# A change to a kernel

A Trainium2 kernel in raw Bass. Each change is traced through the code before it is run; then its result is given, and at the end why.

## The inputs

The reference program's inputs, by name, type and shape:

~~~text
x: float32 [3125, 256]
src: int32 [50000]
dst: int32 [50000]
edge_attr_16: float32 [50000, 16]
edge_attr_3: float32 [50000, 3]
edge_attr_4: float32 [50000, 4]
L0_gnn_W_up0: float32 [64, 64]
L0_gnn_W_up1: float32 [64, 64]
L0_gnn_M1: float32 [16, 64]
L0_gnn_M2: float32 [64, 64]
L0_gnn_M3: float32 [64, 64]
L0_gnn_M4: float32 [64, 256]
L0_gnn_W_lin0: float32 [64, 64]
L0_gnn_W_lin1: float32 [64, 64]
L0_gnn_Wsc0: float32 [64, 64]
L0_gnn_Wsc1: float32 [64, 64]
L0_gnn_Wc0: float32 [64, 5]
L0_gnn_Wc1: float32 [64, 4]
L0_gnn_WB0: float32 [64, 64]
L0_gnn_WB1: float32 [64, 64]
L0_gnn_gamma0: float32 [64]
L0_gnn_beta0: float32 [64]
L0_gnn_gamma1: float32 [64]
L0_ffn_Wr: float32 [256, 8]
L0_ffn_br: float32 [8]
L0_ffn_W1: float32 [8, 256, 256]
L0_ffn_b1: float32 [8, 256]
L0_ffn_g1: float32 [8, 256]
L0_ffn_be1: float32 [8, 256]
L0_ffn_m1: float32 [8, 256]
L0_ffn_v1: float32 [8, 256]
L0_ffn_W2: float32 [8, 256, 256]
L0_ffn_b2: float32 [8, 256]
L0_ffn_g2: float32 [8, 256]
L0_ffn_be2: float32 [8, 256]
L0_ffn_m2: float32 [8, 256]
L0_ffn_v2: float32 [8, 256]
L0_ffn_Wo: float32 [8, 256, 256]
L0_ffn_bo: float32 [8, 256]
L1_gnn_lin_src_w0: float32 [64, 64]
L1_gnn_lin_src_w1: float32 [64, 64]
L1_gnn_lin_dst_w0: float32 [64, 64]
L1_gnn_lin_dst_w1: float32 [64, 64]
L1_gnn_tp1_w00: float32 [64, 64]
L1_gnn_tp1_w11: float32 [64, 64]
L1_gnn_tp1_w01: float32 [64, 64]
L1_gnn_tp1_w10: float32 [64, 64]
L1_gnn_tp2_w00: float32 [64, 64]
L1_gnn_tp2_w11: float32 [64, 64]
L1_gnn_tp2_w01: float32 [64, 64]
L1_gnn_tp2_w10: float32 [64, 64]
L1_gnn_lin_hidden_w0: float32 [64, 64]
L1_gnn_lin_hidden_w1: float32 [64, 64]
L1_gnn_lin_scalar_w: float32 [64, 64]
L1_ffn_Wg: float32 [256, 8]
L1_ffn_bg: float32 [8]
L1_ffn_bias: float32 [8]
L1_ffn_W1: float32 [8, 256, 512]
L1_ffn_b1: float32 [8, 512]
L1_ffn_W2: float32 [8, 512, 256]
L1_ffn_b2: float32 [8, 256]
~~~

## The kernel

This version passes the check below. Parts that the changes do not touch are left out, as marked.

~~~python
from contextlib import ExitStack
import numpy as np
import concourse.bass as bass
from concourse import mybir
F32 = mybir.dt.float32
I32 = mybir.dt.int32
U32 = mybir.dt.uint32
ALU = mybir.AluOpType
ACT = mybir.ActivationFunctionType
AX = mybir.AxisListType.X
N, D, C, E = 3125, 256, 64, 50000
P = 125
NT = N // P
CT = 5
CHUNKS = NT // CT
CN = CT * P
ET = E // P
GT = 4
# ... lines 19 to 21 left out
R, HID = 16, 64
UNROLL = 4
PASSES = (G - 4) // UNROLL
ACC_ROWS = 26 * 128
T2 = 448
NEXP = 8
H1 = 256
H2 = 512
SPLIT = (0, 375, 625)
LN_EPS, BN_EPS = 1e-5, 1e-3
# ... lines 32 to 37 stand in the diff
class Buffers:
    pass
def bc(ap, n, axis):
    v = ap.unsqueeze(axis)
    shape = list(v.shape)
    shape[axis] = n
    return v.broadcast_to(shape)
def linker(eng, sem):
    def link(ins):
        ins.then_inc(sem, 1)
        eng.wait_ge(sem, 1)
        eng.sem_inc(sem, -1)
    return link
def tell(eng, ins, own, *sems):
    ins.then_inc(own, 1)
    eng.wait_ge(own, 1)
    eng.sem_inc(own, -1)
    for s in sems:
        eng.sem_inc(s, 1)
class Signals:
    SHARED = {"dve_step", "act_step", "variance", "deviation", "h_ready", "turned", "hT_ready", "h_free",
              "gates_in_psum", "logits_ready", "exps_ready", "gates_ready", "gates_turned", "gates_T_ready",
              "bias_in_psum", "hidden_in_psum", "hidden_ready", "out_in_psum", "out_added"}
    def __init__(self, nc, ctx):
        self.nc, self.ctx, self.shared = nc, ctx, {}
    def get(self, phase, name):
        if name not in self.SHARED:
            return self.ctx.enter_context(self.nc.semaphore(f"{phase}_{name}"))
# ... lines 66 to 71 stand in the diff
    def sem(name):
        return S.signals.get("su", name)
    S.x = sb("x_nodes", [P, NT, D])
    S.ident = sb("ident", [128, 128])
    S.ones = sb("ones", [P, 128])
    S.src = sb("src_idx", [P, ET], I32)
    S.dst = sb("dst_idx", [P, ET], I32)
    S.dstf = sb("dst_float", [P, ET])
    S.put = sb("scatter_idx", [P, ET], I32)
    S.sh0 = sb("edge_sh", [P, ET, 4])
    S.shn = sb("edge_unit", [P, ET, 3])
    S.q = sb("edge_q", [P, ET])
    S.wh = sb("w_hidden", [128, C])
    S.wm = sb("w_main", [128, D])
    S.lsc = sb("w_scalar", [C, C])
# ... lines 87 to 92 stand in the diff
             for l in range(2)]
# ... lines 94 to 117 stand in the diff
            def _(act):
                act.wait_ge(s_nrm, 1)
                act.sem_inc(s_nrm, -1)
                nc.scalar.activation(nrm[:, :], nrm[:, :], ACT.Sqrt).then_inc(s_root, 1)
            @block.sync
# ... lines 123 to 135 stand in the diff
                link(nc.gpsimd.memset(S.ident[:, :], 0.0))
                link(nc.gpsimd.affine_select(out=S.ident[:, :], in_=S.ident[:, :], compare_op=ALU.not_equal, fill=1.0,
                                             base=0, pattern=[[-1, 128]], channel_multiplier=1))
                link(nc.gpsimd.memset(S.before[:, :], 1.0))
                link(nc.gpsimd.affine_select(out=S.before[:, :], in_=S.before[:, :], compare_op=ALU.is_gt, fill=0.0,
                                             base=0, pattern=[[-1, P]], channel_multiplier=1))
                nc.gpsimd.iota(dumpi[:, :], pattern=[[0, 1]], base=N, channel_multiplier=1).then_inc(s_iota, 1)
# ... lines 143 to 149 stand in the diff
                link(nc.vector.memset(WR[:, :, :], 0.0))
                dve.wait_ge(s_iota, 1)
                nc.vector.tensor_copy(S.dump[:, :], dumpi[:, :])
                dve.wait_ge(s_load, 16 * len(loads))
# ... lines 154 to 162 left out
                link(nc.vector.tensor_tensor(S.shn[:, :, :], ev[:, :, :], bc(nrm[:, :], 3, 2), ALU.mult))
# ... lines 164 to 167 left out
                for i, f in enumerate((k / SQ3, k, k, k)):
# ... lines 169 to 181 left out
                for h in range(2):
                    rows = slice(C * h, C * (h + 1))
                    nc.vector.tensor_scalar(S.wd[rows, 1, rows], pz[4][rows, 0:C], INV_TP, None, ALU.mult)
# ... lines 185 to 188 left out
            def _(pe):
                pe.wait_ge(s_load, 16 * len(loads))
# ... lines 191 to 194 left out
                nc.tensor.matmul(pz[1][:, 0:C], UT[:, 0:2, :].rearrange("p a b -> p (a b)"), F["lh0"], start=True, stop=True)
                nc.tensor.matmul(pz[2][0:C, 0:2 * C], F["lh0"], UT[:, 0:2, :].rearrange("p a b -> p (a b)"),
                                 start=True, stop=True)
                nc.tensor.matmul(pz[2][0:C, 2 * C:4 * C], F["lh1"], UT[:, 2:4, :].rearrange("p a b -> p (a b)"),
                                 start=True, stop=True).then_inc(s_pe, 1)
                pe.wait_ge(s_cp, 2)
                hT = WT[:, 0:2, :].rearrange("p a b -> p (a b)")
                def pair(i):
                    return WR[:, i:i + 2, :].rearrange("p a b -> p (a b)")
                nc.tensor.matmul(pz[3][:, 0:C], hT, F["t00"], start=True, stop=False)
                nc.tensor.matmul(pz[3][:, 0:C], pair(0), F["t11"], start=False, stop=True)
                nc.tensor.matmul(pz[3][:, C:2 * C], hT, F["t01"], start=True, stop=False)
                nc.tensor.matmul(pz[3][:, C:2 * C], pair(2), F["t10"], start=False, stop=True)
                nc.tensor.matmul(pz[3][:, 2 * C:3 * C], pair(4), F["t11"], start=True, stop=True)
                nc.tensor.matmul(pz[5][:, 0:C], hT, S.lsc[:, :], start=True, stop=True)
                nc.tensor.matmul(pz[4][:, 0:C], WDD[:, :, :].rearrange("p a b -> p (a b)"), F["t10"],
                                 start=True, stop=True).then_inc(s_pe, 1)
def statistics(nc, link, x, st):
    for j in range(CT):
        ins = nc.vector.bn_stats(st[:, j, 0:6], x[:, j, :])
    link(ins)
    for j in range(CT):
        ins = nc.vector.bn_aggr(st[:, j, 6:8], st[:, j, 0:6])
# ... lines 218 to 222 left out
        ins = nc.vector.tensor_scalar(h[:, j, :], x[:, j, :], st[:, j, 6:7], st[:, j, 8:9], ALU.subtract, ALU.mult)
    return ins
def normalise(nc, dve, link, x, h, st, s_var, s_std):
    statistics(nc, link, x, st).then_inc(s_var, 1)
    dve.wait_ge(s_std, 1)
    dve.sem_inc(s_std, -1)
    return normed(nc, link, x, h, st)
def root(nc, act, st, s_var, s_std):
    act.wait_ge(s_var, 1)
    act.sem_inc(s_var, -1)
    nc.scalar.activation(st[:, :, 8:9], st[:, :, 8:9], ACT.Sqrt).then_inc(s_std, 1)
def turn(nc, h, ident, pst):
    for i in range(2 * CT):
        j, k = i // 2, i % 2
        ins = nc.tensor.transpose(pst[:, i // 4, (i % 4) * P:(i % 4 + 1) * P], h[:, j, k * 128:(k + 1) * 128],
                                  ident[0:P, 0:P])
    return ins
def turned(nc, pst, hT):
    for i in range(3):
        n = min(4, 2 * CT - 4 * i) // 2
        o = hT[:, :, 2 * i * P:(2 * i + n) * P].rearrange("p k (j e) -> p j k e", j=n)
        ins = nc.scalar.copy(o, pst[:, i, 0:2 * n * P].rearrange("p (j k e) -> p j k e", j=n, k=2))
    return ins
def linear(nc, hT, w0, w1, pso):
    for j in range(CT):
        for k, w in enumerate((w0, w1)):
            o = (j % 2) * 256 + k * 128
            ins = nc.tensor.matmul(pso[:, j // 2, o:o + 128], hT[:, k, j * P:(j + 1) * P], w, start=True, stop=True)
    return ins
def banks(pso, b):
    n = min(2, CT - 2 * b)
    return pso[:, b, 0:256 * n].rearrange("p (n d) -> p n d", d=256), slice(2 * b, 2 * b + n)
def first_nodes(nc, ctx, I, S):
    def sem(name):
        return S.signals.get("fn", name)
    with ExitStack() as loc:
        def tb(name, shape, dt=F32):
# ... lines 260 to 280 stand in the diff
                    sp.sem_inc(s_upc, -1)
# ... lines 282 to 291 stand in the diff
                    dve.sem_inc(s_hfree, -1)
# ... lines 293 to 333 stand in the diff
        self.slot = c % 2
        self.use = it * (UNROLL // 2) + (c // 2 + 1)
        self.deep = c % UNROLL
        self.deep_use = it + (c // UNROLL + 1)
def edge_buffers(nc, loc, S, name):
    def tb(n, shape, dt=F32):
        return loc.enter_context(nc.sbuf_tensor(f"{name}_{n}", shape, dt))
    def sem(n):
        return S.signals.get(name, n)
# ... lines 343 to 345 left out
    B.row = [tb(f"dst_row{s}", [128, GE], I32) for s in range(2)]
# ... lines 347 to 366 left out
def edge_pool(nc, pool, B, table, got, acc):
    def gather(e):
# ... lines 369 to 372 left out
        for j in range(GT):
            pool.indirect_dma_start(got(e.deep, j), None, table,
                                    bass.IndirectOffsetOnAxis(B.take_i[e.deep][:, j:j + 1], 0)).then_inc(B.got[e.deep], 16)
    def scatter(e, before):
        if before is not None:
            pool.wait_ge(B.put[before.slot], 16 * GT * before.use)
# ... lines 379 to 384 left out
        for j in range(GT):
            pool.indirect_dma_start(acc[j], bass.IndirectOffsetOnAxis(B.put_i[e.slot][:, j:j + 1], 0),
                                    B.sum[e.slot][:, j, :], None, compute_op=ALU.add).then_inc(B.put[e.slot], 16)
# ... lines 388 to 401 left out
def load_row(sp, I, B, e):
    sp.wait_ge(B.row_free, 1)
    sp.sem_inc(B.row_free, -1)
    sp.dma_start(B.row[e.slot][:, :], I["dst_row"][:, bass.ds(e.g * GE, GE)].broadcast_to([128, GE])).then_inc(
        B.row_in[e.slot], 16)
def make_same(nc, dve, S, B, e):
    dve.wait_ge(B.msg_free, 1)
    dve.sem_inc(B.msg_free, -1)
    dve.wait_ge(B.row_in[e.slot], 16 * e.use)
# ... lines 411 to 414 left out
def target(nc, dve, S, B, e):
    dve.wait_ge(B.put_free, 1)
    dve.sem_inc(B.put_free, -1)
    nc.vector.tensor_copy(B.put_i[e.slot][:, :], S.put[:, bass.ds(e.g * GT, GT)]).then_inc(B.put_ready, 1)
# ... lines 419 to 424 left out
        ins = nc.tensor.matmul(pss[:, j // 2, (j % 2) * D:(j % 2 + 1) * D], B.same[e.slot][:, j, :],
                               B.msg[e.slot][:, j, :], start=True, stop=True)
# ... lines 427 to 435 left out
        ins = nc.scalar.copy(B.sum[e.slot][:, 2 * b:2 * b + 2, :],
                             pss[:, b, :].rearrange("p (n d) -> p n d", d=D))
    tell(act, ins, B.own, B.sum_ready, B.sum_ps_free)
def first_edges(nc, ctx, I, S):
    with ExitStack() as loc:
        def tb(name, shape, dt=F32):
            return loc.enter_context(nc.sbuf_tensor(f"e1_{name}", shape, dt))
        def sem(n):
            return S.signals.get("e1", n)
# ... lines 445 to 464 left out
        s_w, rbf_in = sem("weights"), [sem(f"rbf_in{s}") for s in range(2)]
        rbf_free, s_m, s_r, s_wp, wp_free, w_ready, w_free = (sem(n) for n in (
            "rbf_free", "hidden_in_psum", "hidden_ready", "tpw_in_psum", "tpw_psum_free", "tpw_ready", "tpw_free"))
        s_link, s_zeroed = sem("dve_step"), sem("blocks_zeroed")
        repeat_ready, count_ready = sem("repeats_ready"), sem("counts_ready")
        def rbf_load(sp, e):
            sp.wait_ge(rbf_free, 1)
            sp.sem_inc(rbf_free, -1)
            sp.dma_start(rbf[e.slot][:, :], I["rbfT"][:, bass.ds(e.g * HE, HE)]).then_inc(rbf_in[e.slot], 16)
        with nc.Block() as block:
            @block.sync
            def _(sp):
                sp.wait_ge(s_zeroed, 1)
                for h in range(2):
                    for to, n in ((M1, "M1"), (M2, "M2"), (M3, "M3")):
                        k = to.shape[0] // 2
                        sp.dma_start(to[h * k:(h + 1) * k, h, :], I[n]).then_inc(s_w, 16)
                    sp.dma_start(M4[h * HID:(h + 1) * HID, :], I["M4"]).then_inc(s_w, 16)
# ... lines 483 to 491 left out
            def _(pe):
                pe.sem_inc(rbf_free, 2)
                pe.sem_inc(B.msg_free, 2)
                pe.wait_ge(s_w, 16 * 8)
                def mlp1(e):
                    pe.wait_ge(rbf_in[e.slot], 16 * e.use)
                    pe.sem_inc(B.passed, 1)
                    nc.tensor.matmul(ps_m[0][:, 0:HE], M1[:, :, :].rearrange("p a b -> p (a b)"), rbf[e.slot][:, :], start=True, stop=True).then_inc(s_m, 1)
# ... lines 500 to 503 left out
                def tpw(e):
# ... lines 505 to 508 left out
                    for j in range(GT):
                        half = slice(j // 2 * HID, (j // 2 + 1) * HID)
# ... lines 511 to 534 left out
            def _(act):
# ... lines 536 to 563 left out
                def sums(e):
                    sums_done(act, B)
                    sum_copy(nc, act, B, e, pss)
# ... lines 567 to 589 left out
            def _(dve):
# ... lines 591 to 594 left out
                dve.sem_inc(s_zeroed, 1)
# ... lines 596 to 600 left out
                def index(e):
                    nc.vector.tensor_copy(B.take_i[e.deep][:, :], S.src[:, bass.ds(e.g * GT, GT)]).then_inc(B.idx_ready, 1)
# ... lines 603 to 658 left out
def load_sums(sp, acc, to, s_in, c):
    for i in range(GT):
        rows = acc[i][0:N, :].rearrange("(p t) d -> p t d", t=NT)
        sp.dma_start(to[:, i, :, :], rows[:, bass.ds(c * CT, CT), :]).then_inc(s_in, 16)
def last_nodes(nc, ctx, I, S):
    def sem(name):
        return S.signals.get("ln", name)
    with ExitStack() as loc:
        def tb(name, shape, dt=F32):
            return loc.enter_context(nc.sbuf_tensor("ln_" + name, shape, dt))
        room = tb("acc", [P, 2 * GT * CT, D])
        a4 = [room[:, i * GT * CT:(i + 1) * GT * CT, :].rearrange("p (g t) d -> p g t d", t=CT) for i in range(2)]
        big = room[:, 0:NT, :]
        h = tb("sum", [P, CT, D])
        hT = [tb(f"hT{i}", [128, 2, CN]) for i in range(2)]
        A, Bm, sq = tb("A", [P, CT, D]), tb("B", [P, CT, D]), tb("sq", [P, CT, 3, C])
        vv, a2, t1, t2, t3 = (tb(n, [P, CT, C]) for n in ("vv", "a2", "t1", "t2", "t3"))
        bd = tb("bd", [128, 4, 128])
# ... lines 677 to 679 left out
        fac, gam = S.fac, S.gam
        pst = loc.enter_context(nc.psum_tensor("ln_pst", [128, 3, 512], F32))
        pso = loc.enter_context(nc.psum_tensor("ln_pso", [P, 3, 512], F32))
        pstat = loc.enter_context(nc.psum_tensor("ln_pstat", [128, 2, 512], F32))
        s_in = [sem(f"acc_in{i}") for i in range(2)]
        (s_bz, s_w, s_a4free, s_h, s_t, s_hT, s_A, s_Ac, s_B, s_t2, s_o, s_od, s_link, s_st, s_sq, s_var, s_std, s_cent,
         s_pass) = (sem(n) for n in (
             "bd_zero", "weights", "acc_free", "sum_ready", "turned", "hT_ready", "A_in_psum", "A_ready", "B_ready",
             "B_turned", "out_in_psum", "out_used", "dve_step", "stat_in_psum", "squares_ready", "variance", "deviation",
             "centred", "dma_waits_passed"))
        s_sqv, s_all = sem("vector_squares_ready"), sem("all_added")
# ... lines 691 to 696 stand in the diff
                sp.sem_inc(s_bz, -1)
# ... lines 698 to 728 stand in the diff
                    dve.sem_inc(s_Ac, -1)
                    A0, A1 = A[:, :, 0:C], A[:, :, C:D].rearrange("p t (k c) -> p t k c", k=3)
                    TT(a2[:, :, :], A0, A0, ALU.mult)
                    link(TT(sq[:, :, :, :], A1, A1, ALU.mult))
                    link(TT(vv[:, :, :], sq[:, :, 0, :], sq[:, :, 1, :], ALU.add))
                    TT(t1[:, :, :], A0, w(wc0, 3), ALU.mult)
                    link(TT(vv[:, :, :], vv[:, :, :], sq[:, :, 2, :], ALU.add))
                    TT(t2[:, :, :], vv[:, :, :], w(wc0, 4), ALU.mult)
                    TT(t3[:, :, :], vv[:, :, :], w(wc0, 2), ALU.mult)
                    link(TT(t1[:, :, :], t1[:, :, :], w(wc0, 1), ALU.add))
                    link(TT(t2[:, :, :], t2[:, :, :], w(wc0, 0), ALU.add))
                    TT(t1[:, :, :], t1[:, :, :], a2[:, :, :], ALU.mult)
                    link(TT(t2[:, :, :], t2[:, :, :], A0, ALU.mult))
                    link(TT(t1[:, :, :], t1[:, :, :], t2[:, :, :], ALU.add))
                    TT(Bm[:, :, 0:C], t1[:, :, :], t3[:, :, :], ALU.add)
                    TT(t2[:, :, :], A0, w(wc1, 1), ALU.mult)
                    TT(vv[:, :, :], vv[:, :, :], w(wc1, 3), ALU.mult)
                    link(TT(a2[:, :, :], a2[:, :, :], w(wc1, 2), ALU.mult))
                    TT(t2[:, :, :], t2[:, :, :], w(wc1, 0), ALU.add)
                    link(TT(a2[:, :, :], a2[:, :, :], vv[:, :, :], ALU.add))
                    link(TT(t2[:, :, :], t2[:, :, :], a2[:, :, :], ALU.add))
                    TT(Bm[:, :, C:D].rearrange("p t (k c) -> p t k c", k=3), A1, bc(t2[:, :, :], 3, 2), ALU.mult).then_inc(s_B, 1)
                def to_skip(c):
                    dve.wait_ge(s_o, 1)
                    dve.sem_inc(s_o, -1)
                    for b in range(3):
                        v, r = banks(pso, b)
                        k = S.skip[:, bass.ds(c * CT + r.start, r.stop - r.start), :]
# ... lines 757 to 767 stand in the diff
                dve.sem_inc(s_st, -1)
                link(TS(mu[:, :], pstat[0:P, 0, 0:C], 1.0 / N, None, ALU.mult))
                TT(S.skip[:, :, 0:C], S.skip[:, :, 0:C], bc(mu[:, :], NT, 1), ALU.subtract).then_inc(s_cent, 1)
                dve.wait_ge(s_st, 2)
                dve.sem_inc(s_st, -2)
                TS(fac[:, 0, :], pstat[0:P, 0, C:2 * C], 1.0 / N, None, ALU.mult)
                link(TS(fac[:, 1:4, :].rearrange("p a b -> p (a b)"), pstat[0:P, 1, 0:3 * C], 1.0 / N, None, ALU.mult))
                link(TT(fac[:, 1, :], fac[:, 1, :], fac[:, 2, :], ALU.add))
                link(TT(fac[:, 1, :], fac[:, 1, :], fac[:, 3, :], ALU.add))
                TS(var[:, 0, :], fac[:, 0, :], LN_EPS, None, ALU.add)
                TS(var[:, 1, :], fac[:, 1, :], 1.0 / 3.0, LN_EPS, ALU.mult, ALU.add).then_inc(s_var, 1)
                dve.wait_ge(s_std, 1)
                dve.sem_inc(s_std, -1)
                link(nc.vector.reciprocal(var[:, :, :], var[:, :, :]))
                TT(fac[:, 0, :], var[:, 0, :], gam[:, 0, :], ALU.mult)
                for k in range(3):
                    ins = TT(fac[:, k + 1, :], var[:, 1, :], gam[:, 2, :], ALU.mult)
                link(ins)
            @block.tensor
            def _(pe):
                def sums_turned():
                    pe.wait_ge(s_h, 1)
                    pe.sem_inc(s_h, -1)
                    turn(nc, h, S.ident, pst).then_inc(s_t, 1)
                    pe.wait_ge(s_hT, 1)
                    pe.sem_inc(s_hT, -1)
                def basis_out():
                    pe.wait_ge(s_B, 1)
                    pe.sem_inc(s_B, -1)
                    turn(nc, Bm, S.ident, pst).then_inc(s_t, 1)
                    pe.wait_ge(s_hT, 1)
                    pe.sem_inc(s_hT, -1)
                    linear(nc, hT[1], bd[:, 2, :], bd[:, 3, :], pso).then_inc(s_o, 1)
                pe.wait_ge(s_w, 16 * 11)
                sums_turned()
                linear(nc, hT[0], bd[:, 0, :], bd[:, 1, :], pso).then_inc(s_A, 1)
                with pe.Fori(0, CHUNKS - 1) as c:
# ... lines 805 to 808 left out
                    linear(nc, hT[0], bd[:, 0, :], bd[:, 1, :], pso).then_inc(s_A, 1)
# ... lines 810 to 825 left out
            def _(act):
                def copy_turned(to):
                    act.wait_ge(s_t, 1)
                    act.sem_inc(s_t, -1)
                    turned(nc, pst, to).then_inc(s_hT, 1)
# ... lines 831 to 845 left out
                nc.scalar.activation(big[:, :, C:D], S.skip[:, :, C:D], ACT.Square).then_inc(s_sqv, 1)
                act.wait_ge(s_cent, 1)
                act.sem_inc(s_cent, -1)
                nc.scalar.activation(big[:, :, 0:C], S.skip[:, :, 0:C], ACT.Square).then_inc(s_sq, 1)
                act.wait_ge(s_var, 1)
                act.sem_inc(s_var, -1)
                nc.scalar.activation(var[:, :, :], var[:, :, :], ACT.Sqrt).then_inc(s_std, 1)
def mixture(nc, ctx, I, S, layer, out=None):
# ... lines 854 to 856 left out
    def sem(name):
        return S.signals.get(pre, name)
    with ExitStack() as loc:
        def tb(name, shape, dt=F32):
            return loc.enter_context(nc.sbuf_tensor(pre + name, shape, dt))
        h, st, hT = tb("h", [P, CT, D]), tb("st", [P, CT, 9]), tb("hT", [128, 2, CN])
        next_hT = tb("next_hT", [128, 2, CN])
        a4 = tb("acc", [P, GT, CT, D]) if layer else None
        hid1 = [tb(f"hid{i}", [128, hid, CN]) for i in range(2)]
# ... lines 866 to 871 left out
        wg = tb("weights", [P, NT, NEXP])
        wgn = tb("next_weights", [P, CT, NEXP])
        wT = tb("weights_T", [NEXP, CN])
        psh = loc.enter_context(nc.psum_tensor(pre + "psh", [128, 4, 512], F32))
        pso = loc.enter_context(nc.psum_tensor(pre + "pso", [P, 3, 512], F32))
        pst = loc.enter_context(nc.psum_tensor(pre + "pst", [128, 512], F32))
        psg = pst[0:P, 0:CT * NEXP]
        bn = tb("bn", [128, 5, 2, 16]) if layer == 0 else None
        b1 = None if layer == 0 else tb("b1", [128, 32])
        (s_w, s_in, s_free4, s_var, s_std, s_h, s_t, s_hT, s_g, s_lg, s_ex, s_wg, s_wt, s_wT, s_b, s_bd, s_m, s_ev, s_o, s_od,
         s_hTc, s_link, s_bnv, s_bns, s_aff, s_pass, s_iota, s_x, s_out) = (sem(n) for n in (
             "small_weights", "acc_in", "acc_free", "variance", "deviation", "h_ready", "turned", "hT_ready", "gates_in_psum",
             "logits_ready", "exps_ready", "gates_ready", "gates_turned", "gates_T_ready", "bias_in_psum", "bias_added",
             "hidden_in_psum", "hidden_ready", "out_in_psum", "out_added", "hT_moved", "dve_step", "bn_variance", "bn_deviation",
             "affine_ready", "dma_waits_passed", "iota", "x_ready", "stored"))
        smalls = [(wr[:, :, :], (I["Wr"] if layer == 0 else I["Wg"]).rearrange("(k p) e -> p k e", p=128)),
                  (bo[:, :], I["bo"] if layer == 0 else I["b2"])]
        if layer == 0:
            smalls += [(br[:, 0, :], I["br"].broadcast_to([P, NEXP])), (bn[:, :, :, :], I["bn"])]
        else:
            smalls += [(br[:, 0, :], I["bg"].broadcast_to([P, NEXP])), (br[:, 1, :], I["bias"].broadcast_to([P, NEXP])), (b1[:, :], I["b1"])]
        with nc.Block() as block:
            @block.sync
# ... lines 895 to 900 stand in the diff
                        sp.wait_ge(s_free4, 1)
                        sp.sem_inc(s_free4, -1)
                        load_sums(sp, S.acc[1], a4, s_in, c)
                    with sp.Fori(0, CHUNKS) as c:
                        sp.wait_ge(s_x, 1)
                        sp.sem_inc(s_x, -1)
                        sp.dma_start(rows[:, bass.ds(c * CT, CT), :], S.x[:, bass.ds(c * CT, CT), :]).then_inc(s_out, 16)
                    sp.wait_ge(s_out, 16 * CHUNKS)
# ... lines 909 to 912 left out
            def _(dve):
# ... lines 914 to 917 left out
                dve.wait_ge(s_w, 16 * len(smalls))
                if layer == 0:
# ... lines 920 to 932 left out
                def norm_begin(n):
                    x = S.x[:, bass.ds(n * CT, CT), :]
                    if layer == 0:
                        k = S.skip[:, bass.ds(n * CT, CT), :]
# ... lines 937 to 939 left out
                    if layer:
                        dve.wait_ge(s_in, 16 * GT * n + 16 * GT)
                        dve.sem_inc(s_pass, 1)
# ... lines 943 to 947 left out
                    statistics(nc, link, x, st).then_inc(s_var, 1)
                def norm_end(n):
                    dve.wait_ge(s_std, 1)
                    dve.sem_inc(s_std, -1)
                    normed(nc, link, S.x[:, bass.ds(n * CT, CT), :], h, st).then_inc(s_h, 1)
                def gates_begin(n):
# ... lines 954 to 956 left out
                    if layer == 0:
                        link(nc.vector.tensor_reduce(s1[:, :, 0], lg[:, :, :], AX, ALU.max))
                        TT(lg[:, :, :], lg[:, :, :], bc(s1[:, :, 0], NEXP, 2), ALU.subtract).then_inc(s_lg, 1)
# ... lines 960 to 987 left out
                def experts(c, ahead):
# ... lines 989 to 996 left out
                    for e in range(NEXP):
                        dve.wait_ge(s_o, 1)
                        dve.sem_inc(s_o, -1)
# ... lines 1000 to 1024 left out
            def _(act):
# ... lines 1026 to 1031 left out
                else:
                    act.wait_ge(s_w, 16 * len(smalls))
                def deviation():
                    root(nc, act, st, s_var, s_std)
                def turned_round(i):
                    act.wait_ge(s_t, 1)
                    act.sem_inc(s_t, -1)
                    n = min(4, 2 * CT - 4 * i) // 2
                    o = next_hT[:, :, 2 * i * P:(2 * i + n) * P].rearrange("p k (j e) -> p j k e", j=n)
                    nc.scalar.copy(o, pst[:, 0:2 * n * P].rearrange("p (j k e) -> p j k e", j=n, k=2)).then_inc(s_hT, 1)
                def exps():
# ... lines 1043 to 1048 left out
                    nc.scalar.copy(hT[:, :, :], next_hT[:, :, :]).then_inc(s_hTc, 1)
                def weights_round(i):
# ... lines 1051 to 1053 left out
                    nc.scalar.copy(wT[:, lo:hi], pst[0:NEXP, 0:hi - lo]).then_inc(s_wT, 1)
# ... lines 1055 to 1093 left out
            def _(pe):
                pe.wait_ge(s_w, 16 * len(smalls))
# ... lines 1096 to 1104 left out
                def output(w, e, src):
# ... lines 1106 to 1111 left out
                    ins.then_inc(s_o, 1)
                def turn_round(i):
# ... lines 1114 to 1122 left out
                    ins.then_inc(s_t, 1)
# ... lines 1124 to 1155 left out
                def experts(ahead):
# ... lines 1157 to 1183 left out
                    else:
                        for e in range(NEXP):
                            for m in range(hid):
# ... lines 1187 to 1189 left out
                                hidden(W[0], e, hT, m)
# ... lines 1191 to 1207 left out
                with pe.Fori(0, CHUNKS - 1) as c:
# ... lines 1209 to 1212 left out
def second_nodes(nc, ctx, I, S):
    def sem(name):
        return S.signals.get("sn", name)
# ... lines 1216 to 1222 stand in the diff
            "dve_step", "variance", "deviation", "h_ready", "turned", "hT_ready", "vectors_in_psum", "row_ready", "table",
            "row_free"))
        with nc.Block() as block:
# ... lines 1226 to 1254 stand in the diff
                        o = (j % 2) * 256
                        nc.tensor.matmul(pso[:, j // 2, o:o + C], hT[:, 0, j * P:(j + 1) * P], S.wd[:, 0, 0:C], start=True, stop=True)
# ... lines 1257 to 1275 stand in the diff
            return loc.enter_context(nc.sbuf_tensor(f"e2_{name}", shape, dt))
        def sem(n):
            return S.signals.get("e2", n)
        B = edge_buffers(nc, loc, S, "e2")
        got = [tb(f"got{s}", [P, GT, C + T2]) for s in range(UNROLL)]
# ... lines 1281 to 1288 left out
        p_t = loc.enter_context(nc.psum_tensor("e2_pt", [128, 512], F32))
        p_h = loc.enter_context(nc.psum_tensor("e2_ph", [C, 512], F32))
        p_c = loc.enter_context(nc.psum_tensor("e2_pc", [P, 2, 512], F32))
        pss = loc.enter_context(nc.psum_tensor("e2_pss", [P, 2, 512], F32))
# ... lines 1293 to 1296 left out
        with nc.Block() as block:
            @block.sync
            def _(sp):
                load_experts(nc, sp, S, 1)
                with sp.Fori(0, G // UNROLL) as it:
                    for c in range(UNROLL):
                        load_row(sp, I, B, Edge(it, c))
            @block.gpsimd
            def _(pool):
                edge_pool(nc, pool, B, S.table2, lambda s, j: got[s][:, j, C:C + T2], S.acc[1])
            @block.tensor
            def _(pe):
                pe.sem_inc(B.msg_free, 2)
                def turn_in(e):
                    pe.wait_ge(y_ready, 1)
                    pe.sem_inc(y_ready, -1)
                    for j in range(GT):
                        ins = nc.tensor.transpose(p_t[:, j * P:(j + 1) * P], got[e.deep][:, j, 0:128], S.ident[0:P, 0:P])
                    ins.then_inc(yx_ps, 1)
# ... lines 1316 to 1350 left out
            def _(act):
# ... lines 1352 to 1354 left out
                def yx_copy():
                    act.wait_ge(yx_ps, 1)
                    act.sem_inc(yx_ps, -1)
                    nc.scalar.copy(yx[:, :], p_t[:, 0:GE]).then_inc(yx_ready, 1)
# ... lines 1359 to 1413 left out
            def _(dve):
# ... lines 1415 to 1422 left out
                def index(e):
                    nc.vector.tensor_copy(B.take_i[e.deep][:, :], S.src[:, bass.ds(e.g * GT, GT)]).then_inc(B.idx_ready, 1)
# ... lines 1425 to 1489 left out
def expert_weights(nc, ctx, S, layer, shapes, arrays):
    S.mw[layer] = [ctx.enter_context(nc.sbuf_tensor(f"mw{layer}_{i}", s, F32)) for i, s in enumerate(shapes)]
    S.mw_loads[layer] = [(t[:, :, :, :].rearrange("p e k h -> p (e k) h"), a.rearrange("e (k p) h -> p (e k) h", p=128))
                         for t, a in zip(S.mw[layer], arrays)]
def load_experts(nc, sp, S, layer):
    for to, fr in S.mw_loads[layer]:
        sp.dma_start(to, fr).then_inc(S.s_mw[layer], 16)
def program(nc, I, out):
    S = State()
    with ExitStack() as ctx:
        S.signals = Signals(nc, ctx)
        for layer in range(2):
            S.s_mw[layer] = ctx.enter_context(nc.semaphore(f"experts{layer}_in"))
        S.mw_in = {0: [(S.s_mw[0], 48)], 1: [(S.s_mw[1], 32)]}
        setup(nc, ctx, I, S)
        with ExitStack() as experts:
            expert_weights(nc, experts, S, 0, [[128, NEXP, 2, H1]] * 3, [I["eW1"], I["eW2"], I["eWo"]])
            S.skip = experts.enter_context(nc.sbuf_tensor("skip", [P, NT, D], F32))
            S.fac = experts.enter_context(nc.sbuf_tensor("node_scale", [P, 4, C], F32))
            S.gam = experts.enter_context(nc.sbuf_tensor("gammas", [P, 3, C], F32))
# ... lines 1510 to 1518 left out
def planar(a, axis):
    a = np.moveaxis(np.asarray(a), axis, -1)
    v = a[..., C:].reshape(a.shape[:-1] + (C, 3))
    v = np.swapaxes(v, -1, -2).reshape(a.shape[:-1] + (3 * C,))
    return np.ascontiguousarray(np.moveaxis(np.concatenate([a[..., :C], v], axis=-1), -1, axis))
def kernel(**inputs):
    import concourse.bacc as bacc
    from concourse.bass_utils import run_bass_kernel_spmd as run
    a = {k: np.asarray(v) for k, v in inputs.items()}
    g0, g1, f0, f1 = "L0_gnn_", "L1_gnn_", "L0_ffn_", "L1_ffn_"
    def tiled(v):
        return np.swapaxes(v.reshape((ET, P) + v.shape[1:]), 0, 1)
# ... lines 1531 to 1533 left out
    arrays = {
# ... lines 1535 to 1539 left out
        "M4": np.concatenate([m4[:, 0], m4[:, 2], m4[:, 1], m4[:, 3]], axis=1),
        "Wup0": a[g0 + "W_up0"], "Wup1": a[g0 + "W_up1"], "Wsc0": a[g0 + "Wsc0"], "Wsc1": a[g0 + "Wsc1"],
        "Wlin0": a[g0 + "W_lin0"], "Wlin1": a[g0 + "W_lin1"], "WB0": a[g0 + "WB0"], "WB1": a[g0 + "WB1"],
        "Wc0r": a[g0 + "Wc0"].T.reshape(1, 5 * C), "Wc1r": a[g0 + "Wc1"].T.reshape(1, 4 * C),
        "gam": np.concatenate([a[g0 + "gamma0"], a[g0 + "beta0"], a[g0 + "gamma1"]]).reshape(1, 3 * C),
        "lsc": a[g1 + "lin_scalar_w"],
        "Wr": planar(a[f0 + "Wr"], 0), "br": a[f0 + "br"].reshape(1, NEXP), "bo": planar(a[f0 + "bo"], 1),
        "bn": np.stack([np.stack([columns(a[f0 + n + s]) for s in "12"], 1) for n in ("g", "b", "be", "m", "v")], 1),
        "eW1": planar(a[f0 + "W1"], 1), "eW2": a[f0 + "W2"], "eWo": planar(a[f0 + "Wo"], 2),
        "Wg": planar(a[f1 + "Wg"], 0), "bg": a[f1 + "bg"].reshape(1, NEXP), "bias": a[f1 + "bias"].reshape(1, NEXP),
        "fW1": planar(a[f1 + "W1"], 1), "b1": columns(a[f1 + "b1"]), "fW2": planar(a[f1 + "W2"], 2),
        "b2": planar(a[f1 + "b2"], 1),
    }
    fac = {"ls0T": a[g1 + "lin_src_w0"].T, "ls1T": a[g1 + "lin_src_w1"].T,
# ... lines 1554 to 1559 stand in the diff
        v = np.ascontiguousarray(v)
# ... lines 1561 to 1567 stand in the diff
    return np.concatenate([y[:, :C], np.swapaxes(y[:, C:].reshape(N, 3, C), 1, 2).reshape(N, 3 * C)], axis=1)
~~~

## The check

Each version is built for the chip and then run in the instruction-level simulator with its race detector on. The run must end, and the outputs must be finite and agree with the reference within bounds. A version can fail by a data race, a semaphore race, a deadlock, NaN or inf, wrong values, a read of memory that it has not written, or a refusal by the build. The simulator fills memory that was never written with NaN and refuses most reads of bytes that still belong to an earlier tile.

## Change 1, to the kernel above

~~~diff
--- before.py
+++ after.py
@@ -32,6 +32,7 @@
 SQ3 = float(np.sqrt(3.0))
 INV_TP = float(1.0 / np.sqrt(2 * C))
 INV_MUL = float(1.0 / np.sqrt(C))
+FACTORS = ("ls0T", "ls1T", "w00", "w11", "w01", "w10", "lh0", "lh1", "t00", "t11", "t01", "t10")
 class State:
     def __init__(self):
         self.mw, self.mw_loads, self.mw_in, self.s_mw = {}, {}, {}, {}
@@ -66,6 +67,9 @@
         if name not in self.shared:
             self.shared[name] = self.ctx.enter_context(self.nc.semaphore(name))
         return self.shared[name]
+def zero_sums(sp, S, layer):
+    for a in S.acc[layer]:
+        sp.dma_start(a.rearrange("(p t) d -> p t d", t=ACC_ROWS // 128), bc(S.zero[:, :], ACC_ROWS // 128, 1)).then_inc(S.zeroed, 16)
 def setup(nc, ctx, I, S):
     def sb(name, shape, dt=F32):
         return ctx.enter_context(nc.sbuf_tensor(name, shape, dt))
@@ -87,6 +91,8 @@
     S.wd = sb("w_vector", [128, 2, 128])
     S.before = sb("earlier_mask", [P, P])
     S.dump = sb("dump_row", [P, 1])
+    S.zero = sb("zero", [128, D])
+    S.x_in, S.zeroed = sem("x_in"), sem("su_acc_zeroed")
     S.table1 = nc.dram_tensor("table1", (N, D), F32, kind="Internal").ap()
     S.table2 = nc.dram_tensor("table2", (N, T2), F32, kind="Internal").ap()
     S.acc = [[nc.dram_tensor(f"acc{l}_{i}", (ACC_ROWS, D), F32, kind="Internal").ap() for i in range(GT)]
@@ -94,24 +100,22 @@
     with ExitStack() as loc:
         def tb(name, shape, dt=F32):
             return loc.enter_context(nc.sbuf_tensor(name, shape, dt))
-        zero = tb("zero", [128, 26, D])
         ev = tb("edge_vec", [P, ET, 3])
         sq = tb("edge_sq", [P, ET, 3])
         nrm = tb("edge_norm", [P, ET])
         dumpi = tb("dump_int", [P, 1], I32)
-        fac = tb("factors", [C, 20, C])
+        fac = tb("factors", [C, len(FACTORS), C])
         UT = tb("prod_T", [C, 4, C])
         WT = tb("full_T", [C, 4, C])
         WR = tb("scaled_T", [C, 6, C])
         WDD = tb("wd_twice", [C, 2, C])
         pz = [loc.enter_context(nc.psum_tensor(f"pz{i}", [128, 512], F32)) for i in range(8)]
-        s_load, s_zeroed, s_zero, s_out = sem("su_loaded"), sem("su_acc_zeroed"), sem("su_zero_ready"), sem("su_x")
+        s_load, s_zero = sem("su_loaded"), sem("su_zero_ready")
         s_iota, s_link, s_ulink, s_pe, s_cp = sem("su_iota"), sem("su_dve_step"), sem("su_pool_step"), sem("su_product"), sem("su_copied")
-        NAMES = ["ls0T", "ls1T", "w00", "w11", "w01", "w10", "lh0", "lh1", "t00", "t11", "t01", "t10"]
         loads = [(S.src[:, :], I["src_pt"]), (S.dst[:, :], I["dst_pt"]), (ev[:, :, :], I["ea3"]), (S.sh0[:, :, :], I["ea4"]),
                  (S.lsc[:, :], I["lsc"])]
-        loads += [(fac[:, i, :], I["fac_" + n]) for i, n in enumerate(NAMES)]
-        F = {n: fac[:, i, :] for i, n in enumerate(NAMES)}
+        loads += [(fac[:, 0:len(FACTORS), :], I["factors"])]
+        F = {n: fac[:, i, :] for i, n in enumerate(FACTORS)}
         s_nrm, s_root = sem("su_norm_sq"), sem("su_norm")
         with nc.Block() as block:
             @block.scalar
@@ -123,13 +127,9 @@
             def _(sp):
                 for to, fr in loads:
                     sp.dma_start(to, fr).then_inc(s_load, 16)
-                sp.dma_start(S.x[:, :, :], I["x"].rearrange("(p t) d -> p t d", t=NT)).then_inc(s_out, 16)
+                sp.dma_start(S.x[:, :, :], I["x"].rearrange("(p t) d -> p t d", t=NT)).then_inc(S.x_in, 16)
                 sp.wait_ge(s_zero, 1)
-                for l in range(2):
-                    for i in range(GT):
-                        sp.dma_start(S.acc[l][i].rearrange("(p t) d -> p t d", t=26), zero[:, :, :]).then_inc(s_zeroed, 16)
-                sp.wait_ge(s_zeroed, 16 * 2 * GT)
-                sp.wait_ge(s_out, 16)
+                zero_sums(sp, S, 0)
             @block.gpsimd
             def _(pool):
                 link = linker(pool, s_ulink)
@@ -143,7 +143,7 @@
             @block.vector
             def _(dve):
                 link = linker(dve, s_link)
-                nc.vector.memset(zero[:, :, :], 0.0).then_inc(s_zero, 1)
+                nc.vector.memset(S.zero[:, :], 0.0).then_inc(s_zero, 1)
                 nc.vector.memset(S.ones[:, :], 1.0)
                 nc.vector.memset(S.wm[0:C, 2 * C:3 * C], 0.0)
                 nc.vector.memset(S.wd[:, :, :], 0.0)
@@ -260,21 +260,22 @@
             return loc.enter_context(nc.sbuf_tensor(name, shape, dt))
         h, st, hT = tb("fn_h", [P, CT, D]), tb("fn_st", [P, CT, 9]), tb("fn_hT", [128, 2, CN])
         up = tb("fn_up", [P, CT, D])
-        bd = tb("fn_bd", [128, 4, 128])
+        bd = tb("fn_bd", [128, 2, 2, 128])
         pst = loc.enter_context(nc.psum_tensor("fn_pst", [128, 3, 512], F32))
-        pso = loc.enter_context(nc.psum_tensor("fn_pso", [P, 3, 512], F32))
+        pso = loc.enter_context(nc.psum_tensor("fn_pso", [P, CT, 512], F32))
         s_bz, s_w, s_link, s_h, s_t, s_hT = sem("bd_zero"), sem("weights"), sem("dve_step"), sem("h_ready"), sem("turned"), sem("hT_ready")
         s_hfree, s_own = sem("h_free"), sem("act_step")
         s_var, s_std = sem("variance"), sem("deviation")
-        s_up, s_upc, s_sc, s_scc, s_upd, s_upg = sem("up"), sem("up_copied"), sem("skip"), sem("skip_copied"), sem("table"), sem("table_ok")
+        s_o, s_oc, s_upc, s_upd, s_upg = sem("out_in_psum"), sem("out_copied"), sem("up_copied"), sem("table"), sem("table_ok")
         with nc.Block() as block:
             @block.sync
             def _(sp):
                 sp.wait_ge(s_bz, 1)
                 sp.sem_inc(s_bz, -1)
-                for i, (a, b) in enumerate(((I["Wup0"], I["Wup1"]), (I["Wup1"], I["Wup1"]), (I["Wsc0"], I["Wsc1"]), (I["Wsc1"], I["Wsc1"]))):
-                    sp.dma_start(bd[0:C, i, 0:C], a).then_inc(s_w, 16)
-                    sp.dma_start(bd[C:128, i, C:128], b).then_inc(s_w, 16)
+                for half, kinds in enumerate(((("Wup0", "Wup1"), ("Wsc0", "Wsc1")), (("Wup1", "Wup1"), ("Wsc1", "Wsc1")))):
+                    for i, (a, b) in enumerate(kinds):
+                        sp.dma_start(bd[0:C, half, i, 0:C], I[a]).then_inc(s_w, 16)
+                        sp.dma_start(bd[C:128, half, i, C:128], I[b]).then_inc(s_w, 16)
                 rows = S.table1.rearrange("(p t) d -> p t d", t=NT)
                 with sp.Fori(0, CHUNKS) as c:
                     sp.wait_ge(s_upc, 1)
@@ -282,10 +283,12 @@
                     sp.dma_start(rows[:, bass.ds(c * CT, CT), :], up[:, :, :]).then_inc(s_upd, 16)
                     sp.wait_ge(s_upd, 16 * c + 16)
                     sp.sem_inc(s_upg, 1)
+                sp.wait_ge(S.zeroed, 16 * GT)
             @block.vector
             def _(dve):
                 link = linker(dve, s_link)
-                nc.vector.memset(bd[:, :, :], 0.0).then_inc(s_bz, 1)
+                nc.vector.memset(bd[:, :, :, :], 0.0).then_inc(s_bz, 1)
+                dve.wait_ge(S.x_in, 16)
                 with dve.Fori(0, CHUNKS) as c:
                     normalise(nc, dve, link, S.x[:, bass.ds(c * CT, CT), :], h, st, s_var, s_std).then_inc(s_h, 1)
                     dve.wait_ge(s_hfree, 1)
@@ -293,41 +296,53 @@
             @block.tensor
             def _(pe):
                 pe.wait_ge(s_w, 16 * 8)
-                with pe.Fori(0, CHUNKS) as c:
+                def turn_in():
                     pe.wait_ge(s_h, 1)
                     pe.sem_inc(s_h, -1)
                     turn(nc, h, S.ident, pst).then_inc(s_t, 1)
+                def out():
                     pe.wait_ge(s_hT, 1)
                     pe.sem_inc(s_hT, -1)
-                    linear(nc, hT, bd[:, 0, :], bd[:, 1, :], pso).then_inc(s_up, 1)
-                    pe.wait_ge(s_scc, 1)
-                    pe.sem_inc(s_scc, -1)
-                    linear(nc, hT, bd[:, 2, :], bd[:, 3, :], pso).then_inc(s_sc, 1)
-                    pe.wait_ge(s_scc, 1)
-                    pe.sem_inc(s_scc, -1)
+                    pe.wait_ge(s_oc, 1)
+                    pe.sem_inc(s_oc, -1)
+                    for j in range(CT):
+                        for k in range(2):
+                            ins = nc.tensor.matmul(pso[:, j, k * 256:(k + 1) * 256], hT[:, k, j * P:(j + 1) * P],
+                                                   bd[:, k, :, :].rearrange("p a b -> p (a b)"), start=True, stop=True)
+                    ins.then_inc(s_o, 1)
+                pe.sem_inc(s_oc, 1)
+                turn_in()
+                with pe.Fori(0, CHUNKS - 1) as c:
+                    out()
+                    turn_in()
+                out()
             @block.scalar
             def _(act):
                 act.sem_inc(s_upg, 1)
-                with act.Fori(0, CHUNKS) as c:
-                    root(nc, act, st, s_var, s_std)
+                def turned_in():
                     act.wait_ge(s_t, 1)
                     act.sem_inc(s_t, -1)
                     act.sem_inc(s_hfree, 1)
                     turned(nc, pst, hT).then_inc(s_hT, 1)
-                    act.wait_ge(s_up, 1)
-                    act.sem_inc(s_up, -1)
+                def out(c):
+                    act.wait_ge(s_o, 1)
+                    act.sem_inc(s_o, -1)
                     act.wait_ge(s_upg, 1)
                     act.sem_inc(s_upg, -1)
-                    for b in range(3):
-                        v, r = banks(pso, b)
-                        ins = nc.scalar.copy(up[:, r, :], v)
-                    tell(act, ins, s_own, s_scc, s_upc)
-                    act.wait_ge(s_sc, 1)
-                    act.sem_inc(s_sc, -1)
-                    for b in range(3):
-                        v, r = banks(pso, b)
-                        ins = nc.scalar.copy(S.skip[:, bass.ds(c * CT + r.start, r.stop - r.start), :], v)
-                    ins.then_inc(s_scc, 1)
+                    v = pso[:, :, :].rearrange("p j (k i e) -> p j k i e", k=2, i=2)
+                    for j in range(CT):
+                        nc.scalar.copy(S.skip[:, bass.ds(c * CT + j, 1), :].rearrange("p a (k e) -> p (a k) e", k=2), v[:, j, :, 1, :])
+                        ins = nc.scalar.copy(up[:, j, :].rearrange("p (k e) -> p k e", k=2), v[:, j, :, 0, :])
+                    tell(act, ins, s_own, s_oc, s_upc)
+                root(nc, act, st, s_var, s_std)
+                turned_in()
+                with act.Fori(0, CHUNKS - 1) as c:
+                    root(nc, act, st, s_var, s_std)
+                    out(c)
+                    turned_in()
+                out(CHUNKS - 1)
+                act.wait_ge(s_oc, 1)
+                act.sem_inc(s_oc, -1)
 class Edge:
     def __init__(self, it, c):
         self.g = it * UNROLL + c
@@ -691,6 +706,8 @@
         with nc.Block() as block:
             @block.sync
             def _(sp):
+                load_sums(sp, S.acc[0], a4[0], s_in[0], 0)
+                load_sums(sp, S.acc[0], a4[1], s_in[1], 1)
                 for to, fr in ((wc0, I["Wc0r"]), (wc1, I["Wc1r"]), (gam, I["gam"])):
                     sp.dma_start(to[:, :, :].rearrange("p a b -> p (a b)"), fr.broadcast_to([P, fr.shape[1]])).then_inc(s_w, 16)
                 sp.wait_ge(s_bz, 1)
@@ -698,31 +715,27 @@
                 for i, (a, b) in enumerate(((I["Wlin0"], I["Wlin1"]), (I["Wlin1"], I["Wlin1"]), (I["WB0"], I["WB1"]), (I["WB1"], I["WB1"]))):
                     sp.dma_start(bd[0:C, i, 0:C], a).then_inc(s_w, 16)
                     sp.dma_start(bd[C:128, i, C:128], b).then_inc(s_w, 16)
-                def sums_in(c, slot):
+                for c in range(2, CHUNKS):
                     sp.wait_ge(s_a4free, 1)
                     sp.sem_inc(s_a4free, -1)
-                    load_sums(sp, S.acc[0], a4[slot], s_in[slot], c)
-                with sp.Fori(0, CHUNKS // 2) as it:
-                    for slot in range(2):
-                        sums_in(it * 2 + slot, slot)
-                sums_in(CHUNKS - 1, 0)
+                    load_sums(sp, S.acc[0], a4[c % 2], s_in[c % 2], c)
             @block.vector
             def _(dve):
                 link = linker(dve, s_link)
                 nc.vector.memset(bd[:, :, :], 0.0).then_inc(s_bz, 1)
-                dve.sem_inc(s_a4free, 2)
                 dve.wait_ge(s_w, 16 * 11)
                 TT, TS = nc.vector.tensor_tensor, nc.vector.tensor_scalar
                 def w(t, i):
                     return bc(t[:, i, :], CT, 1)
-                def sums(it, slot):
+                def sums(it, slot, freed=True):
                     a = a4[slot]
                     dve.wait_ge(s_in[slot], 16 * GT * it + 16 * GT)
                     dve.sem_inc(s_pass, 1)
                     TT(a[:, 0, :, :], a[:, 0, :, :], a[:, 1, :, :], ALU.add)
                     link(TT(a[:, 2, :, :], a[:, 2, :, :], a[:, 3, :, :], ALU.add))
                     link(TT(h[:, :, :], a[:, 0, :, :], a[:, 2, :, :], ALU.add))
-                    dve.sem_inc(s_a4free, 1)
+                    if freed:
+                        dve.sem_inc(s_a4free, 1)
                     dve.sem_inc(s_h, 1)
                 def basis():
                     dve.wait_ge(s_Ac, 1)
@@ -757,11 +770,15 @@
                         ins = TT(k, k, v, ALU.add)
                     ins.then_inc(s_od, 1)
                 sums(0, 0)
-                with dve.Fori(0, CHUNKS // 2) as it:
+                with dve.Fori(0, CHUNKS // 2 - 1) as it:
                     for slot in range(2):
                         basis()
                         sums(it + slot, 1 - slot)
                         to_skip(it * 2 + slot)
+                for c in range(CHUNKS - 3, CHUNKS - 1):
+                    basis()
+                    sums((c + 1) // 2, (c + 1) % 2, freed=False)
+                    to_skip(c)
                 basis()
                 to_skip(CHUNKS - 1)
                 dve.wait_ge(s_st, 1)
@@ -895,6 +912,9 @@
             def _(sp):
                 for to, fr in smalls:
                     sp.dma_start(to, fr).then_inc(s_w, 16)
+                if layer == 0:
+                    zero_sums(sp, S, 1)
+                    sp.wait_ge(S.zeroed, 16 * 2 * GT)
                 if layer:
                     rows = out.rearrange("(p t) d -> p t d", t=NT)
                     with sp.Fori(0, CHUNKS) as c:
@@ -1216,7 +1236,8 @@
     with ExitStack() as loc:
         def tb(name, shape, dt=F32):
             return loc.enter_context(nc.sbuf_tensor("sn_" + name, shape, dt))
-        row, st, hT = tb("row", [P, CT, T2]), tb("st", [P, CT, 9]), tb("hT", [128, 2, CN])
+        row = [tb(f"row{i}", [P, CT, T2]) for i in range(2)]
+        st, hT = tb("st", [P, CT, 9]), tb("hT", [128, 2, CN])
         pst = loc.enter_context(nc.psum_tensor("sn_pst", [128, 3, 512], F32))
         pso = loc.enter_context(nc.psum_tensor("sn_pso", [P, 3, 512], F32))
         s_link, s_var, s_std, s_h, s_t, s_hT, s_d, s_row, s_tab, s_rowfree = (sem(n) for n in (
@@ -1226,29 +1247,38 @@
             @block.sync
             def _(sp):
                 rows = S.table2.rearrange("(p t) d -> p t d", t=NT)
-                with sp.Fori(0, CHUNKS) as c:
+                def store(c, slot):
                     sp.wait_ge(s_row, 1)
                     sp.sem_inc(s_row, -1)
-                    sp.dma_start(rows[:, bass.ds(c * CT, CT), :], row[:, :, :]).then_inc(s_tab, 16)
+                    sp.dma_start(rows[:, bass.ds(c * CT, CT), :], row[slot][:, :, :]).then_inc(s_tab, 16)
                     sp.wait_ge(s_tab, 16 * c + 16)
                     sp.sem_inc(s_rowfree, 1)
+                with sp.Fori(0, CHUNKS // 2) as it:
+                    for slot in range(2):
+                        store(it * 2 + slot, slot)
+                store(CHUNKS - 1, 0)
             @block.vector
             def _(dve):
                 link = linker(dve, s_link)
-                dve.sem_inc(s_rowfree, 1)
-                with dve.Fori(0, CHUNKS) as c:
-                    x = S.x[:, bass.ds(c * CT, CT), :]
+                dve.sem_inc(s_rowfree, 2)
+                def norm(c, slot):
+                    x, h = S.x[:, bass.ds(c * CT, CT), :], row[slot][:, :, 0:D]
                     dve.wait_ge(s_rowfree, 1)
                     dve.sem_inc(s_rowfree, -1)
-                    link(normalise(nc, dve, link, x, row[:, :, 0:D], st, s_var, s_std))
+                    link(normalise(nc, dve, link, x, h, st, s_var, s_std))
                     dve.sem_inc(s_h, 1)
-                    link(nc.vector.tensor_tensor(x, x, row[:, :, 0:D], ALU.add))
+                    link(nc.vector.tensor_tensor(x, x, h, ALU.add))
+                with dve.Fori(0, CHUNKS // 2) as it:
+                    for slot in range(2):
+                        norm(it * 2 + slot, slot)
+                norm(CHUNKS - 1, 0)
             @block.tensor
             def _(pe):
-                with pe.Fori(0, CHUNKS) as c:
+                def turn_in(slot):
                     pe.wait_ge(s_h, 1)
                     pe.sem_inc(s_h, -1)
-                    turn(nc, row, S.ident, pst).then_inc(s_t, 1)
+                    turn(nc, row[slot], S.ident, pst).then_inc(s_t, 1)
+                def out():
                     pe.wait_ge(s_hT, 1)
                     pe.sem_inc(s_hT, -1)
                     for j in range(CT):
@@ -1257,19 +1287,33 @@
                         ins = nc.tensor.matmul(pso[:, j // 2, o + C:o + 3 * C], hT[:, 1, j * P:(j + 1) * P], S.wd[:, 1, :],
                                                start=True, stop=True)
                     ins.then_inc(s_d, 1)
+                turn_in(0)
+                with pe.Fori(0, CHUNKS // 2) as it:
+                    for slot in range(2):
+                        out()
+                        turn_in(1 - slot)
+                out()
             @block.scalar
             def _(act):
-                with act.Fori(0, CHUNKS) as c:
-                    root(nc, act, st, s_var, s_std)
+                def turned_in():
                     act.wait_ge(s_t, 1)
                     act.sem_inc(s_t, -1)
                     turned(nc, pst, hT).then_inc(s_hT, 1)
+                def out(slot):
                     act.wait_ge(s_d, 1)
                     act.sem_inc(s_d, -1)
                     for b in range(3):
                         v, r = banks(pso, b)
-                        ins = nc.scalar.copy(row[:, r, D:T2], v[:, :, 0:3 * C])
+                        ins = nc.scalar.copy(row[slot][:, r, D:T2], v[:, :, 0:3 * C])
                     ins.then_inc(s_row, 1)
+                root(nc, act, st, s_var, s_std)
+                turned_in()
+                with act.Fori(0, CHUNKS // 2) as it:
+                    for slot in range(2):
+                        root(nc, act, st, s_var, s_std)
+                        out(slot)
+                        turned_in()
+                out(0)
 def second_edges(nc, ctx, I, S):
     with ExitStack() as loc:
         def tb(name, shape, dt=F32):
@@ -1554,6 +1598,7 @@
            "w00": a[g1 + "tp1_w00"], "w11": a[g1 + "tp1_w11"], "w01": a[g1 + "tp1_w01"], "w10": a[g1 + "tp1_w10"],
            "lh0": a[g1 + "lin_hidden_w0"], "lh1": a[g1 + "lin_hidden_w1"],
            "t00": a[g1 + "tp2_w00"], "t11": a[g1 + "tp2_w11"], "t01": a[g1 + "tp2_w01"], "t10": a[g1 + "tp2_w10"]}
+    arrays["factors"] = np.stack([fac[n] for n in FACTORS], axis=1)
     nc = bacc.Bacc("TRN2", target_bir_lowering=False, num_devices=1)
     feed = {}
     def given(name, v):
@@ -1561,7 +1606,6 @@
         feed["in_" + name] = v
         return nc.dram_tensor("in_" + name, v.shape, mybir.dt.from_np(v.dtype), kind="ExternalInput").ap()
     I = {name: given(name, v) for name, v in arrays.items()}
-    I.update({"fac_" + name: given("fac_" + name, v) for name, v in fac.items()})
     out = nc.dram_tensor("out", (N, D), F32, kind="ExternalOutput").ap()
     program(nc, I, out)
     y = run(nc, [feed], core_ids=[0]).results[0]["out"]
~~~

### Trace

**Step 1. Hunks in order.**
- FACTORS replaces the local NAMES.
- `zero_sums` is new: DMAs from `S.zero` to `S.acc[layer]`, incrementing `S.zeroed`.
- `setup`: `S.zero` [128,256] persists; `S.x_in` and `S.zeroed` persist; the 26-row `zero` goes; `fac` shrinks from 20 slots to 12; one load replaces twelve; two waits on SP go.
- `first_nodes`: `bd` is [128,2,2,128], `pso` has 5 banks, up and skip share matmuls, and the loops are skewed.
- `last_nodes`: loads of chunks 0 and 1 come first, the loop is static, and `s_a4free` is recounted.
- `mixture` layer 0: SP zeroes `acc[1]` and waits.
- `second_nodes`: two `row` slots, skewed PE and ACT.
- Host: the stacked input `factors`.

**Step 2. Factor load.** Are shape and count consistent? `np.stack(..., axis=1)` over 12 arrays of 64x64 gives [64,12,64], and `fac[:, 0:len(FACTORS), :]` is [64,12,64]. The index order of `F` is FACTORS, the same order as the stack. `loads` is now 5+1 long, and the waiters use `16 * len(loads)`, which is 96. Whether an omitted line of `setup` uses slot 12 or above cannot be seen; every printed use goes through `F`, whose indices end at 11.

**Step 3. Zeroing.** `bc(S.zero[:, :], 26, 1)` is [128,26,256] with a zero step in the source; the destination has 128x26 rows. The Trainium skill's DMA page allows a repeated source, and each destination element is named once. DVE's memset increments `s_zero`, and SP waits for it before issuing. Layer 0 is four DMAs, so `S.zeroed` reaches 64, and `sp.wait_ge(S.zeroed, 16 * GT)` at the end of `first_nodes` needs all 64 before the edge phase scatters. Layer 1 adds four more, issued by SP after that wait; 128 is `16 * 2 * GT`. Neither wait can be met by a partial set.

**Step 4. Who reads `S.x` now that `setup` does not wait?** The first printed reader is DVE in `first_nodes`, after `dve.wait_ge(S.x_in, 16)`, a single DMA's full count. Later users follow that phase.

**Step 5. PSUM and operands in `first_nodes`.** `pst` takes 3 banks and `pso` 5, exactly 8; the `pz` tensors were released with `setup`'s local stack. Each matmul writes `pso[:, j, k*256:(k+1)*256]`, 256 columns in bank j. Does `start=True` on k=1 harm k=0? The PSUM page says the flag clears bits, not data, and neither group accumulates. `bd[:, k, i]` holds for k=0 (Wup0,Wup1), (Wsc0,Wsc1) and for k=1 (Wup1,Wup1), (Wsc1,Wsc1), so column k*256+i*128+e is kind i, feature k*128+e. `v[:, j, :, 0, :]` is [125,2,128] into `up`; i=1 goes into `S.skip`, where merging (a k) is regular, since a has size 1 and step 256 = 2*128. The eight weight DMAs match `16 * 8`, and they follow the memset through `s_bz`.

**Step 6. Skew of `first_nodes`.** PE: turn0; out0, turn1; ...; out3, turn4; out4. ACT: root0, turned0; root1, out0, turned1; ...; out4.
- `pst`: turn1 follows PE's `s_hT` wait in out0, so ACT's reads are over.
- `hT`: turned1 on ACT follows out0's wait on `s_o`, so the matmuls are over.
- `pso`: out1 waits on `s_oc`, sent by `tell` after ACT's last copy.
- `h`: DVE waits on `s_hfree`, sent after `s_t`.
- `up`: out1 waits on `s_upg`, sent by SP after store 0's full count.

Overlap of turn1 with ACT's out0 touches `pst` and `pso`, different banks. `s_oc` gets 1+5 increments; PE takes 5 and ACT's last wait one. Could ACT's final wait steal a token PE needs? ACT's fifth `tell` follows `s_o` from out4, so PE's fifth decrement is past. `s_h`, `s_t`, `s_hT`, `s_o` and `s_hfree` each balance at 5, which matters for the shared ones.

**Step 7. Does that skew deadlock?** root1 needs DVE's statistics for chunk 1, which need `s_hfree` from turned0, already sent. out0 needs only `s_hT` and the initial `s_oc`. Chunk 4: root4, out3, turned4, then out4; PE's out4 waits on tokens sent by then. No cycle.

**Step 8. `last_nodes` counts.** SP loads chunks 0 and 1 freely, then waits for chunks 2, 3 and 4: three takes. DVE frees at `sums(0,0)`, `sums(0,1)` and `sums(1,0)`, since `CHUNKS // 2 - 1` is 1 trip: three frees, for chunks 0, 1, 2. Chunk 4 goes to slot 0 after the third free, which is chunk 2's. The tail calls `sums(1,1)` for chunk 3 and `sums(2,0)` for chunk 4. Slot 0 waits for 64, 128, 192; slot 1 for 64, 128. `basis` runs 2+2+1 times, and `to_skip` gets 0,1,2,3,4. The early loads write fresh local buffers and read `acc[0]`; the wait ending the scatters stands in an omitted part of the previous phase. Previously the initial two tokens were handed out inside this block too, so the change takes away no wait on the scatters. The weight semaphore still totals 3+8 = 11 DMAs.

**Step 9. `second_nodes` slots.** DVE: chunk c uses slot c%2; `s_rowfree` starts at 2, so norm 2 takes store 0's token. SP stores in order, waiting up to 16*4+16 = 80. PE turns slot 0, then `1 - slot`: 1, 0, 1, 0. ACT's out uses 0,1,0,1, then 0. These agree. ACT's write into `row[slot][:, r, D:T2]` for chunk 2 follows `s_d`, PE, `s_h`, and DVE's `s_rowfree`, hence store 0. The store sees DVE's columns through `s_h`, `s_d`, `s_row`.

**Step 10. Is `pso` safe without the former chain through the row store?** PE's out1 waits on `s_hT` from turned1, which ACT issues after out0's copies. The increment sits on turned1's last copy. The PSUM page calls ScalarE's queue strict FIFO, and that an increment on an engine instruction fires on its completion, so out0's reads precede it. Within `turned`, the last of three copies already speaks for the other two. `hT` for turned1 is covered by out0's `s_d` wait, and `pst` for turn1 by PE's `s_hT` wait. `s_h` cannot stack up: norm 2's `s_std` needs root2, behind turned1, behind PE's decrement. PE has 5 turns and 5 outs, ACT 5 roots.

**Step 11. Space.** `second_nodes` grows by 8960 bytes, persistent storage by 1 KiB, and `setup` shrinks. The total of the largest phase cannot be formed from the printed lines.

**Step 12. Forecast.** No fault was met. The riskiest access is PE's rewrite of `pso` in `second_nodes`, closed by `turned(nc, pst, hT).then_inc(s_hT, 1)` issued behind `out(slot)` on ACT's FIFO. What stays open is the omitted `setup` lines and the unseen space total. The version is expected to pass.

Verdict before the run: it passes the check (chance of passing: 84 in 100).

### Result

The version passed the check.

## Why change 1 passed

A near version failed with a semaphore race:

~~~text
SemaphoreRace: DVE (I-237) waits for semaphore $102 su_x_in >= 16, which can be met by SP (I-63) (incremented it to 16) and also by SP (I-67) (incremented it to 80): on hardware the wait may pass after either.
~~~

From that version to this one:

~~~diff
--- before.py
+++ after.py
@@ -128,7 +128,5 @@
                 for to, fr in loads:
                     sp.dma_start(to, fr).then_inc(s_load, 16)
-                rows = I["x"].rearrange("(p t) d -> p t d", t=NT)
-                for c in range(CHUNKS):
-                    sp.dma_start(S.x[:, c * CT:(c + 1) * CT, :], rows[:, c * CT:(c + 1) * CT, :]).then_inc(S.x_in, 16)
+                sp.dma_start(S.x[:, :, :], I["x"].rearrange("(p t) d -> p t d", t=NT)).then_inc(S.x_in, 16)
                 sp.wait_ge(s_zero, 1)
                 zero_sums(sp, S, 0)
@@ -268,5 +266,5 @@
         s_bz, s_w, s_link, s_h, s_t, s_hT = sem("bd_zero"), sem("weights"), sem("dve_step"), sem("h_ready"), sem("turned"), sem("hT_ready")
         s_hfree, s_own = sem("h_free"), sem("act_step")
-        s_var, s_std, s_pass = sem("variance"), sem("deviation"), sem("dma_waits_passed")
+        s_var, s_std = sem("variance"), sem("deviation")
         s_o, s_oc, s_upc, s_upd, s_upg = sem("out_in_psum"), sem("out_copied"), sem("up_copied"), sem("table"), sem("table_ok")
         with nc.Block() as block:
@@ -291,7 +289,6 @@
                 link = linker(dve, s_link)
                 nc.vector.memset(bd[:, :, :, :], 0.0).then_inc(s_bz, 1)
+                dve.wait_ge(S.x_in, 16)
                 with dve.Fori(0, CHUNKS) as c:
-                    dve.wait_ge(S.x_in, 16 * c + 16)
-                    dve.sem_inc(s_pass, 1)
                     normalise(nc, dve, link, S.x[:, bass.ds(c * CT, CT), :], h, st, s_var, s_std).then_inc(s_h, 1)
                     dve.wait_ge(s_hfree, 1)
~~~

It holds because SP now fills `S.x` with one DMA, `sp.dma_start(S.x[:, :, :], ...).then_inc(S.x_in, 16)`, and DVE waits once, `dve.wait_ge(S.x_in, 16)`, before its loop. Only that DMA increments `S.x_in`, so 16 means that all of `S.x` has landed. `setup` no longer waits for this load, which leaves that DVE line as its guard.

The near version split the load into `CHUNKS` = 5 DMAs on the same semaphore and had DVE wait for `16 * c + 16`. Nothing ordered the five DMAs against each other. The message says that the wait for 16 can be met by I-63, which raises the count to 16, and by I-67, which raises it to 80; these are likely the first and the last chunk load.

The deciding rule is in the message and in the Trainium skill's DMA page: when DMAs in flight share a semaphore, a partial count does not tell whose bytes have landed, since increments from a later DMA's engines can fill it. `S.zeroed` avoids this too: its waits take the full 64 and 128, and the second four DMAs are issued after the first wait.

On a chip. No chip run of this version is shown, and a pass in the simulator leaves that open.

The trace in hindsight. The forecast was right. Step 4 decided it: "a single DMA's full count" is exactly what separates this version from the near one. The recounts agree: 96 for the loads, 64 and 128 for the zeroing, six increments and six takes on `s_oc`, three frees against three takes on `s_a4free`, 8960 bytes for the second row.

Step 12 ranked the `pso` rewrite as riskiest; the near run shows that the load of `S.x` was a place that did break. Steps 2, 8 and 11 rested on left-out lines: other uses of `fac`, the wait that ends the scatters, and the space total. The pass settles these for the build and the simulator only.

To carry over. When a wait is moved from the issuing engine to a consumer, count the DMAs that can be in flight on its semaphore. A threshold that counts DMAs' increments is sound only if every increment of that semaphore that it does not count is ordered after the wait or after the increments that it counts.
